# A change to a kernel

A Trainium2 kernel in raw Bass. Each change is traced through the code before it is run; then its result is given, and at the end why.

## The inputs

From the reference program:

~~~python
kernel_name = 'mk_prb_d1_jaxref_r4_c44b06'
~~~

The reference program's inputs, by name, type and shape:

~~~text
L0_attn_x: float32 [2, 2048, 256]
L0_attn_W_Q: float32 [16, 64, 256]
L0_attn_b_Q: float32 [16, 64]
L0_attn_W_K: float32 [16, 64, 256]
L0_attn_b_K: float32 [16, 64]
L0_attn_W_V: float32 [16, 64, 256]
L0_attn_b_V: float32 [16, 64]
L0_attn_W_O: float32 [16, 256, 64]
L0_attn_b_O: float32 [256]
L0_ffn_router_weight: float32 [32, 256]
L0_ffn_e_score_correction_bias: float32 [32]
L0_ffn_gate_up_proj: float32 [32, 256, 256]
L0_ffn_down_proj: float32 [32, 256, 128]
L0_ffn_shared_gate: float32 [512, 256]
L0_ffn_shared_up: float32 [512, 256]
L0_ffn_shared_down: float32 [256, 512]
~~~

## The kernel

This version passes the check below. Parts that the changes do not touch are left out, as marked.

~~~python
from contextlib import ExitStack
import concourse.bass as bass
from concourse import mybir
F32 = mybir.dt.float32
F32R = mybir.dt.float32r
BF16 = mybir.dt.bfloat16
U32 = mybir.dt.uint32
ALU = mybir.AluOpType
ACT = mybir.ActivationFunctionType
AX = mybir.AxisListType
P = 128
B, T, D = 2, 2048, 256
TOK = B * T
NT = TOK // P
DK = D // P
H, DH = 16, 64
E, K = 32, 8
I, SI = 128, 512
CAP = 512
LIMIT, SCALE, EPS = 7.0, 2.5, 1e-5
CH = 512
NC = TOK // CH
TPC = CH // P
NS = T // P
SLOTS = E * CAP
def wait_pos(eng, sem, value):
    if not isinstance(value, int) or value > 0:
        eng.wait_ge(sem, value)
def wait_apart(eng, sem, value, passed):
    if isinstance(value, int):
        wait_pos(eng, sem, value)
    else:
        eng.wait_ge(sem, value)
        eng.sem_inc(passed, 1)
class Memory:
    def __init__(self, nc, stack, tag):
        self.nc, self.stack, self.tag = nc, stack, tag
    def sb(self, name, shape, dt=F32):
        return self.stack.enter_context(self.nc.sbuf_tensor(f"{self.tag}_{name}", shape, dt))
    def ps(self, name, shape, dt=F32):
        return self.stack.enter_context(self.nc.psum_tensor(f"{self.tag}_{name}", shape, dt))
    def sem(self, name):
        return self.stack.enter_context(self.nc.semaphore(f"{self.tag}_{name}"))
    def sems(self, name, n):
        return [self.sem(f"{name}{i}") for i in range(n)]
def project_and_route(nc, io, scr, keep, ahead):
    with ExitStack() as stack:
# ... lines 48 to 51 left out
        xnT = m.sb("xnT", [P, DK, TOK])
        wq = m.sb("wq", [P, DK, H * DH])
        wk = m.sb("wk", [P, DK, H * DH])
        wv = m.sb("wv", [P, DK, H * DH])
        wg = m.sb("wg", [P, DK, SI])
        wu = m.sb("wu", [P, DK, SI])
# ... lines 58 to 60 left out
        bk = m.sb("bk", [P, H // 2])
        bv = m.sb("bv", [P, H * DH])
        bo = m.sb("bo", [P, D])
        eb = m.sb("eb", [P, E])
# ... lines 65 to 133 left out
        XG = NT // 4
        ZR = SLOTS // P // 4
        N_WEIGHTS = 11
        ROUTED = 3
        ZEROS_FIRST = 10
        COUNTS_AT = 7
        EXPERTS_AT = 24
        def qk_units(c):
            for u in range(H):
                yield c * H + u, u, u % 2, u // 2
        @block.sync
        def _(sp):
# ... lines 146 to 159 left out
            def zero_rows(g):
                sp.dma_start(scr["xbuf"].rearrange("(g p r) d -> g p (r d)", p=P, r=4)[g], zeros
                             ).then_inc(zero_stored, 16)
# ... lines 163 to 165 left out
            def store_qk(c):
                for n, u, is_key, pair in qk_units(c):
                    dst = scr["k"].rearrange("(x a) t -> a x t", a=2) if is_key else scr["q"]
                    wait_apart(sp, qk_lo, n + 1, sp_waits)
                    for part, src in ((0, part_hi), (1, part_lo)):
                        sp.dma_start(dst[part, pair * P:(pair + 1) * P, bass.ds(c * CH, CH)],
                                     src[:, u % 4, :].bitcast(F32)).then_inc(qk_stored[u % 4], 16)
                    if isinstance(n, int) and n % 2 and ZEROS_FIRST + n // 2 < ZR:
                        zero_rows(ZEROS_FIRST + n // 2)
            for c in range(ROUTED):
# ... lines 176 to 181 left out
            for t in range(NT):
                if t == EXPERTS_AT:
                    for q in range(2):
                        sp.wait_ge(scattered[q], NT // 2 * K * 16)
                    for e in range(2):
                        load_expert(sp, io, scr, ahead, e, e)
                for half in range(2):
                    n = 2 * t + half
                    wait_apart(sp, v_summed, n + 1, sp_waits)
                    sp.dma_start(scr["v"][half * 8:half * 8 + 8, :, t, :].rearrange("h p c -> p h c"),
                                 v_rows[:, n % 4, :].rearrange("p (h c) -> p h c", c=DH)
                                 ).then_inc(v_stored[n % 4], 16)
            for n in range(4):
# ... lines 195 to 249 left out
        @block.scalar
        def _(act):
            def sigmoid(c):
                act.wait_ge(logits_done, c + 1)
                wait_pos(act, scores_turned, c - 1)
                nc.scalar.activation(score_T[:, c % 2, :], ps[0:E, 6 + c % 2, :], ACT.Sigmoid
                                     ).then_inc(sigmoid_done, 1)
            for c in range(NC):
                for n in (2 * c, 2 * c + 1):
                    act.wait_ge(xt_ready, n + 1)
                    nc.scalar.copy(xnT[:, n % 2, c * CH:(c + 1) * CH], ps[:, n % 4, :]).then_inc(xnT_done, 1)
                if c:
                    sigmoid(c - 1)
            sigmoid(NC - 1)
            for half in range(2):
                act.wait_ge(scores_turned, (half + 1) * NC // 2)
                nc.scalar.copy(score[:, half * 16:half * 16 + 16, :],
                               ps[:, 4 + half, :].rearrange("p (t e) -> p t e", e=E)).then_inc(score_done, 1)
            def qk_high(c):
                for n, u, is_key, pair in qk_units(c):
                    bias = (bk if is_key else bq)[:, pair:pair + 1]
                    act.wait_ge(qk_ready, n + 1)
                    wait_pos(act, qk_stored[u % 4], (c * 4 + u // 4) * 32)
                    nc.scalar.activation(part_hi[:, u % 4, :], ps[:, 4 + u % 4, :], ACT.Identity, bias=bias
                                         ).then_inc(qk_hi, 1)
                    if isinstance(c, int):
                        wait_pos(act, qk_lo, n - 1)
                        nc.scalar.activation(qk_sums[:, u % 2, :], ps[:, 4 + u % 4, :], ACT.Identity, bias=bias
                                             ).then_inc(qk_sum, 1)
            for c in range(ROUTED):
                qk_high(c)
            with act.Fori(0, NC) as c:
                for u in range(4):
                    act.wait_ge(gu_ready, c * 4 + u + 1)
                    nc.scalar.activation(silu_g[:, u % 2, :], ps[:, 2 * (u % 2), :], ACT.Silu
                                         ).then_inc(silu_done, 1)
            with act.Fori(ROUTED, NC) as c:
                qk_high(c)
        @block.vector
        def _(dve):
            nc.vector.memset(zeros, 0.0).then_inc(zero_made, 1)
            for g in range(4):
# ... lines 292 to 302 left out
                for t in tiles:
                    last = nc.vector.tensor_scalar(xn[:, t, :], x_sb[:, t, :], moments[:, t, 0:1],
                                                   rstd[:, t:t + 1], ALU.subtract, ALU.mult)
                    if t % TPC == TPC - 1:
                        last.then_inc(xn_done, 1)
            steps = [0]
            def link(ins):
                steps[0] += 1
                ins.then_inc(route_step, 1)
                dve.wait_ge(route_step, steps[0])
# ... lines 313 to 319 left out
            for t in range(NT):
                last = nc.vector.max(top[:, t, :], key[:, t, :])
            link(last)
            for t in range(NT):
# ... lines 324 to 327 left out
            link(nc.vector.tensor_tensor(mask[:, :, :], ta[:, :, :], key[:, :, :], ALU.not_equal))
            link(nc.vector.tensor_tensor(weight[:, :, :], score[:, :, :], mask[:, :, :], ALU.mult))
            link(nc.vector.tensor_reduce(wsum[:, :], weight[:, :, :], AX.X, ALU.add))
            link(nc.vector.tensor_scalar(wsum[:, :], wsum[:, :], 1e-20, None, ALU.add))
            link(nc.vector.reciprocal(wsum[:, :], wsum[:, :]))
            link(nc.vector.tensor_tensor(weight[:, :, :], weight[:, :, :],
                                         wsum[:, :].unsqueeze(2).to_broadcast([P, NT, E]), ALU.mult))
            nc.vector.tensor_scalar(weight[:, :, :], weight[:, :, :], SCALE, None, ALU.mult)
            dve.wait_ge(counts_done, 1)
            counts = ps[:, 2:4, :].rearrange("p b (t e) -> p (b t) e", e=E)
# ... lines 338 to 347 left out
            link(nc.vector.scalar_tensor_tensor(out=b[:, :, :], in0=a[:, :, :], scalar=float(CAP),
                                                in1=mask[:, :, :], op0=ALU.is_lt, op1=ALU.mult))
            dve.wait_ge(consts_made, 1)
            link(nc.vector.tensor_tensor(a[:, :, :], a[:, :, :], ebase[:, :, :], ALU.add))
            link(nc.vector.tensor_tensor(key[:, :, :], a[:, :, :], b[:, :, :], ALU.mult))
            for t in range(NT):
                last = nc.vector.max(top[:, t, :], key[:, t, :])
            link(last)
            rows = ta[:, 0:K, :].rearrange("p k e -> p (k e)")
            flat = top[:, :, :].rearrange("p t k -> p (t k)")
            link(nc.vector.tensor_scalar(rows, flat, 0.0, spare[:, :], ALU.is_equal, ALU.mult))
            nc.vector.scalar_tensor_tensor(out=keep["index"][:, :, :].rearrange("p t k -> p (t k)"), in0=rows,
                                           scalar=-1.0, in1=flat, op0=ALU.add, op1=ALU.add
                                           ).then_inc(index_done, 1)
            dve.wait_ge(index_done, 1)
            for k in range(K):
                link(nc.vector.tensor_tensor(ta[:, :, :], key[:, :, :],
                                             top[:, :, k:k + 1].to_broadcast([P, NT, E]), ALU.is_equal))
                link(nc.vector.tensor_tensor(tb[:, :, :], ta[:, :, :], weight[:, :, :], ALU.mult))
                nc.vector.tensor_reduce(keep["gain"][:, :, k:k + 1], tb[:, :, :], AX.X, ALU.add)
            def shared(c):
                for u in range(4):
# ... lines 370 to 372 left out
                    nc.vector.tensor_tensor(hid[:, u, :], silu_g[:, u % 2, :], ps[:, 2 * (u % 2) + 1, :],
                                            ALU.mult).then_inc(hid_done, 1)
                dve.wait_ge(down_ready, c + 1)
                wait_pos(dve, base_stored, c * 16)
# ... lines 377 to 385 left out
            with dve.Fori(ROUTED, NC) as c:
                for n, u, is_key, pair in qk_units(c):
                    bias = (bk if is_key else bq)[:, pair:pair + 1]
                    dve.wait_ge(qk_hi, n + 1)
                    nc.vector.scalar_tensor_tensor(out=part_lo[:, u % 4, :], in0=ps[:, 4 + u % 4, :], scalar=bias,
                                                   in1=part_hi[:, u % 4, :].bitcast(F32), op0=ALU.add,
                                                   op1=ALU.subtract).then_inc(qk_lo, 1)
# ... lines 393 to 400 left out
        def _(pe):
            def logits(c):
                pe.wait_ge(xnT_done, 2 * c + 2)
                wait_pos(pe, sigmoid_done, c - 1)
                for k in range(DK):
                    last = nc.tensor.matmul(ps[0:E, 6 + c % 2, :], wr[:, k, :], xnT[:, k, c * CH:(c + 1) * CH],
                                            start=(k == 0), stop=(k == DK - 1))
                last.then_inc(logits_done, 1)
            def turn_scores(c):
                pe.wait_ge(sigmoid_done, c + 1)
                for t in range(c * TPC, (c + 1) * TPC):
                    last = nc.tensor.transpose(ps[:, 4 + t // 16, (t % 16) * E:(t % 16 + 1) * E],
                                               score_T[:, c % 2, t % TPC * P:(t % TPC + 1) * P],
                                               keep["ident"][0:E, 0:E])
                last.then_inc(scores_turned, 1)
# ... lines 416 to 434 left out
            def counts():
                pe.wait_ge(mask_done, 1)
                for h in range(2):
                    nc.tensor.matmul(ps[:, h, :], earlier[:, :], maskb[:, h * 512:(h + 1) * 512],
                                     start=True, stop=True)
                    last = nc.tensor.matmul(ps[:, 2 + h, :], onesb[:, :], maskb[:, h * 512:(h + 1) * 512],
                                            start=True, stop=True)
                last.then_inc(counts_done, 1)
            pe.wait_ge(weights_loaded, N_WEIGHTS * 16)
            pe.wait_ge(score_done, 2)
            def qk(c):
                for n, u, is_key, pair in qk_units(c):
                    w = wk if is_key else wq
                    wait_pos(pe, qk_lo, n - 3)
                    for k in range(DK):
                        last = nc.tensor.matmul(ps[:, 4 + u % 4, :], w[:, k, pair * P:(pair + 1) * P],
                                                xnT[:, k, bass.ds(c * CH, CH)],
                                                start=(k == 0), stop=(k == DK - 1))
                    last.then_inc(qk_ready, 1)
                    if isinstance(c, int) and n == COUNTS_AT:
                        counts()
            def gate_up(c, u):
                wait_pos(pe, hid_done, c * 4 + u - 1)
                for bank, w in ((2 * (u % 2), wg), (2 * (u % 2) + 1, wu)):
                    for k in range(DK):
                        last = nc.tensor.matmul(ps[:, bank, :], w[:, k, u * P:(u + 1) * P],
                                                xnT[:, k, bass.ds(c * CH, CH)],
                                                start=(k == 0), stop=(k == DK - 1))
                last.then_inc(gu_ready, 1)
# ... lines 464 to 488 left out
            for n in range(2 * NT):
                t, half = n // 2, n % 2
                wait_pos(pe, v_summed, n - 3)
                for k in range(DK):
                    last = nc.tensor.matmul(ps[:, n % 4, :], xnT[:, k, t * P:(t + 1) * P],
                                            wv[:, k, half * 512:(half + 1) * 512],
                                            start=(k == 0), stop=(k == DK - 1))
                last.then_inc(v_ready, 1)
def load_expert(sp, io, scr, ahead, e, q):
    sp.dma_start(ahead["xe"][:, q, :, :], scr["xbuf"][bass.ds(e * CAP, CAP), :]
                 .rearrange("(t p) d -> p t d", p=P)).then_inc(ahead["loaded"][q], 16)
    sp.dma_start(ahead["gu"][:, q, :, :], io["gu"][bass.ds(e, 1), :, :, :]
                 .rearrange("a p k o -> p (a k) o")).then_inc(ahead["loaded"][q], 16)
    sp.dma_start(ahead["dn"][:, q, :], io["dn"][bass.ds(e, 1), :, :]
                 .rearrange("a p d -> p (a d)")).then_inc(ahead["loaded"][q], 16)
def run_experts(nc, io, scr, keep, ahead, start):
    with ExitStack() as stack:
        m = Memory(nc, stack, "ex")
        ps = m.ps("ps", [P, 8, CH])
        CT = CAP // P
# ... lines 509 to 531 left out
            def load(i):
                for q in range(2):
                    e = 2 * i + q
                    wait_apart(sp, turned, 2 * i + q - 1, sp_waits)
                    wait_apart(sp, gu_ready, 2 * i + q - 1, sp_waits)
                    wait_apart(sp, dn_kept, 2 * i + q - 1, sp_waits)
                    load_expert(sp, io, scr, ahead, e, q)
# ... lines 539 to 544 left out
        def _(pool):
            def store(i):
                for q in range(2):
                    e = 2 * i + q
                    wait_apart(pool, ye_done, 2 * i + q + 1, pool_waits)
                    pool.dma_start(scr["ye"][bass.ds(e * CAP, CAP), :].rearrange("(t p) d -> p t d", p=P),
                                   ye[:, q, :, :]).then_inc(stored[q], 16)
            with pool.Fori(0, E // 2) as i:
                store(i)
        @block.scalar
        def _(act):
            def turn(i, q):
                n = 2 * i + q
                act.wait_ge(turned, n + 1)
                nc.scalar.copy(xeT[:, q, :, :], ps[:, 0:2, :]).then_inc(xeT_done, 1)
            def down(i, q):
                n = 2 * i + q
                act.wait_ge(down_ready, n + 1)
                wait_pos(act, stored[q], i * 16)
                nc.scalar.copy(ye[:, q, :, :].rearrange("p t d -> p (t d)"),
                               ps[:, 2:4, :].rearrange("p b c -> p (b c)")).then_inc(ye_done, 1)
            def silu(i, q):
                n = 2 * i + q
                act.wait_ge(gate_done, n + 1)
                nc.scalar.activation(silu_g[:, q, :], gate[:, q, :], ACT.Silu).then_inc(silu_done, 1)
            for q in range(2):
                turn(0, q)
                silu(0, q)
            def both(i):
                for q in range(2):
                    turn(i, q)
                    down(i - 1, q)
                    silu(i, q)
            both(1)
            with act.Fori(2, E // 2) as i:
                both(i)
            for q in range(2):
                down(E // 2 - 1, q)
        @block.vector
        def _(dve):
            def hidden(i):
                for q in range(2):
# ... lines 587 to 590 left out
                    nc.vector.tensor_scalar(gate[:, q, :], ps[:, 4 + 2 * q, :], LIMIT, None, ALU.min
                                            ).then_inc(gate_done, 1)
                    nc.vector.tensor_scalar(up[:, q, :], ps[:, 5 + 2 * q, :], LIMIT, -LIMIT, ALU.min, ALU.max
                                            ).then_inc(up_done, 1)
                    dve.wait_ge(up_done, n + 1)
                    dve.wait_ge(silu_done, n + 1)
                    nc.vector.tensor_tensor(hid[:, q, :], silu_g[:, q, :], up[:, q, :], ALU.mult
                                            ).then_inc(hid_done, 1)
            hidden(0)
            with dve.Fori(1, E // 2) as i:
                hidden(i)
        @block.tensor
        def _(pe):
            def turn(i, q):
                pe.wait_ge(loaded[q], i * 48 + 48)
                wait_pos(pe, xeT_done, 2 * i + q)
                for k in range(DK):
                    for t in range(CT):
                        last = nc.tensor.transpose(ps[:, k, t * P:(t + 1) * P],
                                                   xe[:, q, t, k * P:(k + 1) * P], keep["ident"][:, :])
                last.then_inc(turned, 1)
            def gate_up(i, q):
                n = 2 * i + q
                pe.wait_ge(xeT_done, n + 1)
                wait_pos(pe, up_done, n - 1)
                for side in range(2):
                    for k in range(DK):
                        last = nc.tensor.matmul(ps[:, 4 + 2 * q + side, :], gu[:, q, k, side * I:(side + 1) * I],
                                                xeT[:, q, k, :], start=(k == 0), stop=(k == DK - 1))
                last.then_inc(gu_ready, 1)
            def down(i, q):
                n = 2 * i + q
                pe.wait_ge(hid_done, n + 1)
                pe.wait_ge(dn_kept, n + 1)
                wait_pos(pe, ye_done, n)
                for t in range(CT):
                    last = nc.tensor.matmul(ps[:, 2 + t // 2, (t % 2) * D:(t % 2 + 1) * D],
                                            hid[:, q, t * P:(t + 1) * P], dn_old[:, q, :], start=True, stop=True)
                last.then_inc(down_ready, 1)
            for q in range(2):
                turn(0, q)
                gate_up(0, q)
            def both(i):
                for q in range(2):
                    turn(i, q)
                    down(i - 1, q)
                    gate_up(i, q)
            both(1)
            with pe.Fori(2, E // 2) as i:
                both(i)
            for q in range(2):
                down(E // 2 - 1, q)
GT = 4
TILES = T // P
GROUPS = TILES // GT
QD = P // 32
MOVED = 14
TURNED = NS - MOVED
PV_LAG = 2 * GT + 1
OUT_LAG = 3 * GT + 2
LAST = OUT_LAG + TILES
PV_PLACES = ((12, 16), (0, 4), (4, 8), (8, 12))
FETCHED = {2: (0, 2), 6: (2, 5), 10: (5, 8)}
SCALED = {6: (0, 2), 10: (2, 5), 14: (5, 8)}
ADDED = {8: (0, 2), 12: (2, 5), 15: (5, 8)}
RING = 4
FIRST_TILES = (14, 15, 13, 12)
ACROSS = (0, 2, 1, 3)
EARLY = ((0, 2), (4, 6))
LATE = (2, 4)
PV_BANK, TURN_BANK = 6, 7
def load_q(sp, scr, start, b, h, g):
    for part, dst in ((0, start["q_hh"]), (1, start["q_ll"])):
        src = scr["q"][part, bass.ds(h * DH, DH), b * T + g * CH:b * T + (g + 1) * CH]
        sp.dma_start(dst[:, g % 2, :].bitcast(F32), src.unsqueeze(1).to_broadcast([DH, 2, CH])
                     ).then_inc(start["q_loaded"][g % 2], 16)
def load_k(sp, scr, start, b, h, side, part):
    keys = slice(part * T // 2, (part + 1) * T // 2)
    sp.dma_start(start["k_hl"][:, side, keys].bitcast(F32),
                 scr["k"][bass.ds(h * P, P), b * T + part * T // 2:b * T + (part + 1) * T // 2]
                 ).then_inc(start["k_loaded"][side], 16)
def attend(nc, io, scr, keep, ahead, start):
    with ExitStack() as stack:
        m = Memory(nc, stack, "at")
        ps = m.ps("ps", [P, 8, CH])
        q_hh, q_ll, k_hl, q_loaded, k_loaded = (start[name] for name in ("q_hh", "q_ll", "k_hl",
                                                                         "q_loaded", "k_loaded"))
        v = m.sb("v", [P, NS, DH])
        wo = ahead["dn"]
        oT = ahead["xe"][:, 0, :, :].rearrange("p t d -> p (t d)").rearrange("p (g c) -> p g c", c=CH)
        prob = m.sb("prob", [P, 2, T])
        blocks = m.sb("blocks", [P, 2, QD, GT, MOVED, 32])
        moved = m.sb("moved", [P, 2, QD, GT, MOVED, 32])
        turned_sb = m.sb("turned_sb", [P, 2, TURNED, QD, GT, 32])
        acc = start["acc"]
        half_max = m.sb("half_max", [P, 2, 2])
        neg_max = m.sb("neg_max", [P, 2])
        half_sum = m.sb("half_sum", [P, TILES, 2])
        total = m.sb("total", [P, TILES])
        inv = m.sb("inv", [P, TILES])
        g_index = m.sb("g_index", [P, K], U32)
        g_gain = m.sb("g_gain", [P, K])
        rows_first = ahead["gu"][:, :, :, :].rearrange("p q k o -> p (q k) o")
        rows_last = ahead["xe"][:, 1, :, :]
        scaled_sb = m.sb("scaled", [P, RING, D])
        v_loaded = m.sems("v_loaded", GT)
        wo_loaded = m.sems("wo_loaded", 2)
        early_scored = m.sem("early_scored")
        late_scored = m.sem("late_scored")
        max_step = m.sem("max_step")
        max_done = m.sem("max_done")
        early_exp = m.sem("early_exp")
        late_exp = m.sem("late_exp")
        blocks_done = m.sem("blocks_done")
        exchanged = m.sems("exchanged", 2)
        diag_done = m.sem("diag_done")
        turned = m.sem("turned")
        copied = m.sem("copied")
        pv_done = m.sem("pv_done")
        oT_done = m.sem("oT_done")
        sum_step = m.sem("sum_step")
        inv_done = m.sem("inv_done")
        projected = m.sem("projected")
        scaled = m.sem("scaled")
        added = m.sem("added")
        base_loaded = m.sems("base_loaded", 4)
        first_stored = m.sems("first_stored", 4)
        out_stored = m.sem("out_stored")
        g_staged = m.sem("g_staged")
        gathered = m.sems("gathered", 3)
        g_scaled = m.sem("g_scaled")
        g_added = m.sem("g_added")
        sp_waits, pool_waits, act_waits = m.sem("sp_waits"), m.sem("pool_waits"), m.sem("act_waits")
        block = stack.enter_context(nc.Block())
        def slots(b, h):
            single = isinstance(h, tuple) and len(h) == 1
            i, u = (0, 0) if single else h if isinstance(h, tuple) else (0, h)
            h = h[0] if single else 2 * i + u
            head = b * H + h
            pair, side = b * (H // 2) + i + u // 2, u % 2
            opens = b == 0 and isinstance(h, int) and h == 0
            for s in range(LAST if b == B - 1 and isinstance(h, int) and h == H - 1 else TILES):
                tile = head * TILES + s
                back = [(s - 1) // GT, (s - PV_LAG) // GT, (s - OUT_LAG) // GT]
                turn = not opens or s >= 1
                pv = not opens or s >= PV_LAG
                out = not opens or s >= OUT_LAG
                yield dict(
                    s=s, h=h, head=head, tile=tile, scores=s < TILES, side=side, pair=pair,
                    out_side=1 - side if s < OUT_LAG else side, out_pair=pair - 1 if s < OUT_LAG and not side else pair,
                    diag=(head * GROUPS + (s - 5) // GT, (s - 5) // GT % 2, (s - 5) % GT)
                    if (not opens or s >= 5) and s < TILES + 5 and (s - 5) % GT < 2 else None,
                    turn=(head * GROUPS + back[0], back[0] % 2, (s - 1) % GT) if turn and s <= TILES else None,
                    late=(not opens or s >= 2) and s <= TILES + 1,
                    pv=(head * GROUPS + back[1], back[1] % GROUPS, (s - PV_LAG) % GT)
                    if pv and s < PV_LAG + TILES else None,
                    out=(head * GROUPS + back[2], back[2] % GROUPS, (s - OUT_LAG) % GT, s < OUT_LAG)
                    if out and s < OUT_LAG + TILES else None)
        def over_heads(eng, body):
            for b in range(B):
                for s in slots(b, 0):
                    body(b, 0, s)
                with nc.Fori(0, H // 2 - 1, engines=[eng.engine], hint_back_edge=True) as i:
                    for u in (1, 2):
                        for s in slots(b, (i, u)):
                            body(b, (i, u), s)
                for s in slots(b, H - 1):
                    body(b, H - 1, s)
        def over_single_heads(eng, body):
            for b in range(B):
                for s in slots(b, 0):
                    body(b, 0, s)
                with nc.Fori(1, H - 1, engines=[eng.engine], hint_back_edge=True) as h:
                    for s in slots(b, (h,)):
                        body(b, (h,), s)
                for s in slots(b, H - 1):
                    body(b, H - 1, s)
        def exchanges(head, g):
            return (head * (GROUPS // 2) + g // 2 + 1) * (QD * (QD - 1) * 16)
        @block.sync
        def _(sp):
            def next_q(b, h, g):
                group = (b * H + h) * GROUPS + g
                wait_apart(sp, late_scored, GT * (group - 1), sp_waits)
                load_q(sp, scr, start, b, h, g)
            def next_k(b, h, side, part):
                wait_apart(sp, late_scored, (b * H + h - 1) * TILES, sp_waits)
                load_k(sp, scr, start, b, h, side, part)
            def load_v(b, h, place):
                wait_apart(sp, pv_done, GT * ((b * H + h) * GROUPS - 1) + place + 1, sp_waits)
                first, end = PV_PLACES[place]
                sp.dma_start(v[:, first:end, :],
                             scr["v"][bass.ds(h, 1), :, b * NS + first:b * NS + end, :]
                             .rearrange("a p t c -> p (a t) c")).then_inc(v_loaded[place], 16)
            def load_wo(b, h, side):
                wait_apart(sp, projected, (b * H + h - 1) * TILES + 1, sp_waits)
                sp.dma_start(wo[:, side, :], io["wo"][bass.ds(h, 1), :, :].rearrange("a p d -> p (a d)")
                             ).then_inc(wo_loaded[side], 16)
            def exchange(b, h, g):
                group = (b * H + h) * GROUPS + g
                wait_apart(sp, pv_done, GT * (group - 1), sp_waits)
                wait_apart(sp, blocks_done, GT * (group + 1), sp_waits)
                for turn in range(1, QD):
                    for r, c in zip(ACROSS, ACROSS[turn:] + ACROSS[:turn]):
                        sp.dma_start(moved[c * 32:(c + 1) * 32, g % 2, r, :, :, :],
                                     blocks[r * 32:(r + 1) * 32, g % 2, c, :, :, :]
                                     ).then_inc(exchanged[g % 2], 16)
            def load_base(b, q):
                tiles = slice(q * GT, (q + 1) * GT)
                if b:
                    sp.wait_ge(first_stored[q], 16)
                elif q == GROUPS // 2:
                    for side in range(2):
                        sp.wait_ge(start["ye_stored"][side], E // 2 * 16)
                sp.dma_start(acc[:, tiles, :], scr["base"][:, b * TILES + q * GT:b * TILES + (q + 1) * GT, :]
                             ).then_inc(base_loaded[q], 16)
            def store_first(q):
                sp.wait_ge(added, (H - 1) * TILES + (q + 1) * GT)
                sp.dma_start(io["out"][q * GT * P:(q + 1) * GT * P, :].rearrange("(t p) d -> p t d", p=P),
                             acc[:, q * GT:(q + 1) * GT, :]).then_inc(first_stored[q], 16)
            def renew(b, h, step):
                if not isinstance(h, int) or h > 0:
                    return
                if b == 0:
                    load_base(0, step)
                if b == 1:
                    store_first(step)
                    if step:
                        load_base(1, step - 1)
                    if step == GROUPS - 1:
                        load_base(1, step)
            def store_out(b):
                for t in range(TILES):
                    sp.wait_ge(added, ((b + 1) * H - 1) * TILES + t + 1)
                    sp.dma_start(io["out"][(b * TILES + t) * P:(b * TILES + t + 1) * P, :], acc[:, t, :]
                                 ).then_inc(out_stored, 16)
            def head_loads(b, h, side, before, following):
# ... lines 828 to 835 left out
                load_wo(b, h, side)
                for place in range(1, GT):
                    load_v(b, h, place)
                next_q(b, h, 3)
                if following is not None:
# ... lines 841 to 848 left out
            for b in range(B):
                head_loads(b, 0, 0, (b - 1, H - 1) if b else None, (b, 1))
                with sp.Fori(0, H // 2 - 1) as i:
                    for u in (1, 2):
                        head_loads(b, 2 * i + u, u % 2, (b, 2 * i + u - 1), (b, 2 * i + u + 1))
                head_loads(b, H - 1, 1, (b, H - 2), (b + 1, 0) if b + 1 < B else None)
            exchange(B - 1, H - 1, GROUPS - 1)
            store_out(B - 1)
# ... lines 857 to 859 left out
        def row(k):
            return rows_first[:, k, :] if k < K // 2 else rows_last[:, k - K // 2, :]
        def wait_gathered(eng, n, slot, passed):
            first, end = FETCHED[slot]
            wait_apart(eng, gathered[slot // GT], n * (end - first) * 16 + (end - first) * 16, passed)
        @block.gpsimd
        def _(pool):
            def fetch(b, s):
                h, n = s["h"], s["head"]
                first, end = FETCHED[s["s"]]
                if first == 0:
                    tile = b * TILES + h
                    nc.gpsimd.tensor_copy(g_index[:, :], keep["index"][:, bass.ds(tile, 1), :]
                                          .rearrange("p a k -> p (a k)"))
                    nc.gpsimd.tensor_copy(g_gain[:, :], keep["gain"][:, bass.ds(tile, 1), :]
                                          .rearrange("p a k -> p (a k)")).then_inc(g_staged, 1)
                    wait_apart(pool, g_staged, n + 1, pool_waits)
# ... lines 877 to 881 left out
            def routed(b, s):
                h, n = s["h"], s["head"]
                first, end = ADDED[s["s"]]
                into = acc[:, bass.ds(h, 1), :].rearrange("p a d -> p (a d)")
                for k in range(first, end):
                    wait_apart(pool, g_scaled, n * K + k + 1, pool_waits)
                    nc.gpsimd.tensor_tensor(into, into, row(k), ALU.add).then_inc(g_added, 1)
                    wait_apart(pool, g_added, n * K + k + 1, pool_waits)
            def diagonal(group, parity, half):
                wait_apart(pool, blocks_done, GT * (group + 1), pool_waits)
                wait_apart(pool, pv_done, GT * (group - 1), pool_waits)
                for r in (2 * half, 2 * half + 1):
                    nc.gpsimd.tensor_copy(moved[r * 32:(r + 1) * 32, parity, r, :, :, :],
                                          blocks[r * 32:(r + 1) * 32, parity, r, :, :, :]).then_inc(diag_done, 1)
                wait_apart(pool, diag_done, QD * group + 2 * half + 2, pool_waits)
            def body(b, h, s):
                i = s["s"]
                if i == 0 and isinstance(h, tuple):
                    for q in range(GROUPS):
                        pool.wait_ge(base_loaded[q], 16 * (b + 1))
                if s["out"]:
                    group, g, j, behind = s["out"]
                    n, t = group * GT + j, g * GT + j
                    if h == 0 and not behind:
                        pool.wait_ge(base_loaded[t // GT], 16 * (b + 1))
                    wait_apart(pool, scaled, n + 1, pool_waits)
                    nc.gpsimd.tensor_tensor(acc[:, t, :], acc[:, t, :], scaled_sb[:, t % RING, :], ALU.add
                                            ).then_inc(added, 1)
                    wait_apart(pool, added, n + 1, pool_waits)
                if h == 0 and i in ADDED:
                    pool.wait_ge(base_loaded[0], 16 * (b + 1))
                if s["pv"] and s["pv"][2] == 0:
                    group, g, _ = s["pv"]
                    tiles = slice(g * GT, (g + 1) * GT)
                    wait_apart(pool, early_exp, GT * (group + 1), pool_waits)
                    nc.gpsimd.tensor_tensor(total[:, tiles], half_sum[:, tiles, 0], half_sum[:, tiles, 1], ALU.add
                                            ).then_inc(sum_step, 1)
                    wait_apart(pool, sum_step, group + 1, pool_waits)
                if i - 3 in FETCHED:
                    wait_gathered(pool, s["head"], i - 3, pool_waits)
                if s["diag"]:
                    diagonal(*s["diag"])
                if i in FETCHED:
                    fetch(b, s)
                if i in ADDED:
                    routed(b, s)
            for q in range(2):
                pool.wait_ge(start["ye_stored"][q], E // 2 * 16)
            over_single_heads(pool, body)
        @block.tensor
        def _(pe):
            def score(s, half):
                i, head, tile = s["s"], s["head"], s["tile"]
                g, j, side = i // GT, i % GT, s["side"]
                if half == 0:
                    if j == 0:
                        pe.wait_ge(q_loaded[g % 2], 32 * (head * 2 + g // 2) + 32)
                    if i == 0:
                        pe.wait_ge(k_loaded[side], 32 * s["pair"] + 32)
                    wait_pos(pe, early_exp, tile - 1)
                    banks, done = EARLY[i % 2], early_scored
                else:
                    wait_pos(pe, late_exp, tile)
                    banks, done = LATE, late_scored
                for u, bank in enumerate(range(*banks)):
                    c = 2 * half + u
                    for q, first in ((q_hh, True), (q_ll, False)):
                        last = nc.tensor.matmul(ps[:, bank, :], q[:, g % 2, j * P:(j + 1) * P],
                                                k_hl[:, side, c * CH:(c + 1) * CH],
                                                start=first, stop=not first)
                last.then_inc(done, 1)
            def transpose(s):
                tile = s["tile"] - 2
                pe.wait_ge(late_exp, tile + 1)
                wait_pos(pe, copied, tile)
                if s["out"]:
                    wait_pos(pe, scaled, s["out"][0] * GT + s["out"][2])
                for j in range(TURNED):
                    t = MOVED + j
                    last = nc.tensor.transpose(ps[:, TURN_BANK, j * P:(j + 1) * P],
                                               prob[:, s["s"] % 2, t * P:(t + 1) * P], keep["ident"][:, :])
                last.then_inc(turned, 1)
            def times_v(s):
                group, g, place = s["pv"]
                parity = g % 2
                tiles = range(*PV_PLACES[place])
                if place == 0:
                    tiles = FIRST_TILES
                    pe.wait_ge(copied, GT * (group + 1))
                    wait_pos(pe, oT_done, group)
                pe.wait_ge(v_loaded[place], 16 * (s["head"] + (1 if s["s"] >= PV_LAG else 0)))
                for n, t in enumerate(tiles):
                    if place == 0 and n == 2:
                        pe.wait_ge(diag_done, QD * (group + 1))
                        pe.wait_ge(exchanged[parity], exchanges(s["head"] - (1 if s["s"] < PV_LAG else 0), g))
                    side = t % 2 * DH
                    p_T = moved[:, parity, :, :, t, :] if t < MOVED else turned_sb[:, parity, t - MOVED, :, :, :]
                    last = nc.tensor.matmul(ps[side:side + DH, PV_BANK, :], v[:, t, :], p_T,
                                            start=(place == 0 and n < 2),
                                            stop=(place == GT - 1 and n >= len(tiles) - 2))
                last.then_inc(pv_done, 1)
            def project(s):
                group, g, j, behind = s["out"]
                n = group * GT + j
                if j == 0:
                    pe.wait_ge(oT_done, group + 1)
                    pe.wait_ge(wo_loaded[s["out_side"]], 16 * s["out_pair"] + 16)
                wait_pos(pe, scaled, n)
                if s["late"]:
                    pe.wait_ge(copied, s["tile"] - 1)
                for side in (0, DH):
                    last = nc.tensor.matmul(ps[side:side + DH, TURN_BANK, 0:D],
                                            oT[:, g % 2, j * P + side:j * P + side + DH], wo[:, s["out_side"], :],
                                            start=True, stop=True)
                last.then_inc(projected, 1)
            def body(b, h, s):
                if s["late"]:
                    transpose(s)
                if s["scores"]:
                    score(s, 0)
                    score(s, 1)
                if s["out"]:
                    project(s)
                if s["pv"]:
                    times_v(s)
            over_heads(pe, body)
        @block.scalar
        def _(act):
            def take(s):
                group, parity, j = s["turn"]
                act.wait_ge(turned, s["tile"])
                wait_pos(act, pv_done, GT * (group - 2) + 1)
                nc.scalar.copy(turned_sb[:, parity, :, :, j, :],
                               ps[:, TURN_BANK, 0:TURNED * P].rearrange("p (t r c) -> p t r c", r=QD, c=32)).then_inc(copied, 1)
            def exponent(s, half):
                i, tile = s["s"], s["tile"]
                wait_pos(act, blocks_done, tile - 1)
                if half == 1:
                    act.wait_ge(max_done, tile + 1)
                    wait_pos(act, turned, tile - 1)
                    banks, done = LATE, late_exp
                else:
                    banks, done = EARLY[i % 2], early_exp
                nc.scalar.activation(prob[:, i % 2, half * 1024:(half + 1) * 1024],
                                     ps[:, banks[0]:banks[1], :].rearrange("p b c -> p (b c)"),
                                     ACT.Exp, bias=neg_max[:, i % 2:i % 2 + 1], scale=DH ** -0.5,
                                     accum_out=half_sum[:, i % TILES, half:half + 1]).then_inc(done, 1)
            def scale_out(s):
                group, g, j, _ = s["out"]
                n, t = group * GT + j, g * GT + j
                act.wait_ge(projected, n + 1)
                if j == 0:
                    act.wait_ge(inv_done, group + 1)
                wait_pos(act, added, n + 1 - (RING if s["s"] >= 2 else 2))
                nc.scalar.activation(scaled_sb[:, t % RING, :], ps[:, TURN_BANK, 0:D], ACT.Identity,
                                     scale=inv[:, t:t + 1]).then_inc(scaled, 1)
            def body(b, h, s):
                if s["out"]:
                    scale_out(s)
                if s["scores"]:
                    exponent(s, 1)
                if s["turn"]:
                    take(s)
                if s["scores"]:
                    exponent(s, 0)
                if s["pv"] and s["pv"][2] == GT - 1:
                    group, g, _ = s["pv"]
                    act.wait_ge(pv_done, GT * (group + 1))
                    wait_pos(act, projected, GT * (group - 1) + 1)
                    nc.scalar.copy(oT[:, g % 2, :].rearrange("p (j r c) -> p r j c", r=QD, c=32),
                                   ps[:, PV_BANK, :].rearrange("p (r j c) -> p r j c", j=GT, c=32)
                                   ).then_inc(oT_done, 1)
                if s["s"] in SCALED:
                    first, end = SCALED[s["s"]]
                    wait_gathered(act, s["head"], s["s"] - 4, act_waits)
                    for k in range(first, end):
                        nc.scalar.activation(row(k), row(k), ACT.Identity, scale=g_gain[:, k:k + 1]
                                             ).then_inc(g_scaled, 1)
            over_single_heads(act, body)
        @block.vector
        def _(dve):
            def maximum(s, half):
                i, tile = s["s"], s["tile"]
                dve.wait_ge(late_scored if half else early_scored, tile + 1)
                banks = LATE if half else EARLY[i % 2]
                nc.vector.tensor_reduce(half_max[:, i % 2, half:half + 1], ps[:, banks[0]:banks[1], :],
                                        AX.XY, ALU.max).then_inc(max_step, 1)
                if half == 1:
                    dve.wait_ge(max_step, 2 * tile + 2)
                    wait_pos(dve, early_exp, tile - 1)
                    nc.vector.tensor_scalar(neg_max[:, i % 2:i % 2 + 1], half_max[:, i % 2, 0:1],
                                            half_max[:, i % 2, 1:2], -(DH ** -0.5), ALU.max, ALU.mult
                                            ).then_inc(max_done, 1)
            def turn_blocks(s):
                group, parity, j = s["turn"]
                g = (s["s"] - 1) // GT % GROUPS
                back = 1 if s["s"] == 0 else 0
                dve.wait_ge(early_exp, s["tile"])
                if j == 0:
                    wait_pos(dve, exchanged[parity], exchanges(s["head"] - back, g) - QD * (QD - 1) * 16)
                    wait_pos(dve, diag_done, QD * (group - 1))
                nc.vector.transpose(blocks[:, parity, :, j, :, :].rearrange("p c t k -> p t c k"),
                                    prob[:, (s["s"] - 1) % 2, 0:MOVED * P].rearrange("p (t c k) -> p t c k", c=QD, k=32)
                                    ).then_inc(blocks_done, 1)
            def body(b, h, s):
                if s["scores"]:
                    maximum(s, 0)
                    maximum(s, 1)
                if s["turn"]:
                    turn_blocks(s)
                if s["pv"] and s["pv"][2] == 3:
                    group, g, _ = s["pv"]
                    tiles = slice(g * GT, (g + 1) * GT)
                    dve.wait_ge(sum_step, group + 1)
                    nc.vector.reciprocal(inv[:, tiles], total[:, tiles]).then_inc(inv_done, 1)
            over_single_heads(dve, body)
def build(nc, io):
    scr = {
        "xbuf": nc.dram_tensor("xbuf", (SLOTS, D), F32, kind="Internal").ap(),
        "ye": nc.dram_tensor("ye", (SLOTS + P, D), F32, kind="Internal").ap(),
        "q": nc.dram_tensor("q_parts", (2, H * DH, TOK), F32, kind="Internal").ap(),
        "k": nc.dram_tensor("k_parts", (H * P, TOK), F32, kind="Internal").ap(),
        "v": nc.dram_tensor("v_rows", (H, P, NT, DH), F32, kind="Internal").ap(),
        "base": nc.dram_tensor("base", (P, NT, D), F32, kind="Internal").ap(),
    }
    with ExitStack() as stack:
        m = Memory(nc, stack, "keep")
        keep = {
            "ident": m.sb("ident", [P, P]),
            "index": m.sb("index", [P, NT, K], U32),
            "gain": m.sb("gain", [P, NT, K]),
        }
        with ExitStack() as across:
            n = Memory(nc, across, "ahead")
            ahead = {
                "xe": n.sb("xe", [P, 2, CAP // P, D]),
                "gu": n.sb("gu", [P, 2, DK, 2 * I]),
                "dn": n.sb("dn", [P, 2, D]),
                "loaded": n.sems("loaded", 2),
            }
            project_and_route(nc, io, scr, keep, ahead)
            start = {
                "q_hh": n.sb("q_hh", [P, 2, CH], F32R),
                "q_ll": n.sb("q_ll", [P, 2, CH], F32R),
                "k_hl": n.sb("k_hl", [P, 2, T], F32R),
                "q_loaded": n.sems("q_loaded", 2),
                "acc": n.sb("acc", [P, TILES, D]),
                "ye_stored": n.sems("ye_stored", 2),
# ... lines 1130 to 1133 left out
def kernel(**inputs):
# ... lines 1135 to 1138 left out
    def halves(w):
        return w.T.reshape(DK, P, -1).transpose(1, 0, 2)
    wo = a["L0_attn_W_O"].transpose(0, 2, 1)
    gu = a["L0_ffn_gate_up_proj"].transpose(0, 2, 1).reshape(E, DK, P, 2 * I)
    laid = {
        "x": a["L0_attn_x"].reshape(TOK, D),
        "wq": halves(a["L0_attn_W_Q"].reshape(H * DH, D)),
        "wk": halves(a["L0_attn_W_K"].reshape(H * DH, D)),
        "wv": halves(a["L0_attn_W_V"].reshape(H * DH, D)),
        "bq": a["L0_attn_b_Q"].reshape(H // 2, P).T,
        "bk": a["L0_attn_b_K"].reshape(H // 2, P).T,
        "bv": a["L0_attn_b_V"].reshape(H * DH),
        "bo": a["L0_attn_b_O"],
        "wo": np.concatenate([wo, wo], axis=1),
# ... lines 1153 to 1162 left out
    for name, v in laid.items():
        v = np.ascontiguousarray(v)
        arrays[f"in_{name}"] = v
        io[name] = nc.dram_tensor(f"in_{name}", v.shape, mybir.dt.from_np(v.dtype), kind="ExternalInput").ap()
    io["out"] = nc.dram_tensor("out", (TOK, D), F32, kind="ExternalOutput").ap()
# ... lines 1168 to 1171 left out
~~~

## The check

Each version is built for the chip and then run in the instruction-level simulator with its race detector on. The run must end, and the outputs must be finite and agree with the reference within bounds. A version can fail by a data race, a semaphore race, a deadlock, NaN or inf, wrong values, a read of memory that it has not written, or a refusal by the build. The simulator fills memory that was never written with NaN and refuses most reads of bytes that still belong to an earlier tile.

## Change 1, to the kernel above

~~~diff
--- before.py
+++ after.py
@@ -644,7 +644,7 @@
 TILES = T // P
 GROUPS = TILES // GT
 QD = P // 32
-MOVED = 14
+MOVED = 15
 TURNED = NS - MOVED
 PV_LAG = 2 * GT + 1
 OUT_LAG = 3 * GT + 2
@@ -685,6 +685,8 @@
         acc = start["acc"]
         half_max = m.sb("half_max", [P, 2, 2])
         neg_max = m.sb("neg_max", [P, 2])
+        neg_early = m.sb("neg_early", [P, 2])
+        excess = m.sb("excess", [P, 2])
         half_sum = m.sb("half_sum", [P, TILES, 2])
         total = m.sb("total", [P, TILES])
         inv = m.sb("inv", [P, TILES])
@@ -698,7 +700,7 @@
         early_scored = m.sem("early_scored")
         late_scored = m.sem("late_scored")
         max_step = m.sem("max_step")
-        max_done = m.sem("max_done")
+        join_step = m.sem("join_step")
         early_exp = m.sem("early_exp")
         late_exp = m.sem("late_exp")
         blocks_done = m.sem("blocks_done")
@@ -1017,7 +1019,7 @@
                 i, tile = s["s"], s["tile"]
                 wait_pos(act, blocks_done, tile - 1)
                 if half == 1:
-                    act.wait_ge(max_done, tile + 1)
+                    act.wait_ge(join_step, 3 * tile + 3)
                     wait_pos(act, turned, tile - 1)
                     banks, done = LATE, late_exp
                 else:
@@ -1026,6 +1028,20 @@
                                      ps[:, banks[0]:banks[1], :].rearrange("p b c -> p (b c)"),
                                      ACT.Exp, bias=neg_max[:, i % 2:i % 2 + 1], scale=DH ** -0.5,
                                      accum_out=half_sum[:, i % TILES, half:half + 1]).then_inc(done, 1)
+            def scale_early_max(s):
+                i, tile = s["s"], s["tile"]
+                act.wait_ge(max_step, 2 * tile + 1)
+                nc.scalar.activation(neg_early[:, i % 2:i % 2 + 1], half_max[:, i % 2, 0:1], ACT.Identity,
+                                     scale=DH ** -0.5).then_inc(join_step, 1)
+            def join_max(s):
+                i, tile = s["s"], s["tile"]
+                act.wait_ge(join_step, 3 * tile + 1)
+                act.wait_ge(max_step, 2 * tile + 2)
+                nc.scalar.activation(excess[:, i % 2:i % 2 + 1], half_max[:, i % 2, 1:2], ACT.Relu,
+                                     bias=neg_early[:, i % 2:i % 2 + 1], scale=DH ** -0.5).then_inc(join_step, 1)
+                act.wait_ge(join_step, 3 * tile + 2)
+                nc.scalar.activation(neg_max[:, i % 2:i % 2 + 1], excess[:, i % 2:i % 2 + 1], ACT.Identity,
+                                     bias=neg_early[:, i % 2:i % 2 + 1], scale=-1.0).then_inc(join_step, 1)
             def scale_out(s):
                 group, g, j, _ = s["out"]
                 n, t = group * GT + j, g * GT + j
@@ -1036,9 +1052,12 @@
                 nc.scalar.activation(scaled_sb[:, t % RING, :], ps[:, TURN_BANK, 0:D], ACT.Identity,
                                      scale=inv[:, t:t + 1]).then_inc(scaled, 1)
             def body(b, h, s):
+                if s["scores"]:
+                    scale_early_max(s)
                 if s["out"]:
                     scale_out(s)
                 if s["scores"]:
+                    join_max(s)
                     exponent(s, 1)
                 if s["turn"]:
                     take(s)
@@ -1064,14 +1083,12 @@
                 i, tile = s["s"], s["tile"]
                 dve.wait_ge(late_scored if half else early_scored, tile + 1)
                 banks = LATE if half else EARLY[i % 2]
+                if half == 0:
+                    wait_pos(dve, join_step, 3 * (tile - 2) + 1)
+                else:
+                    wait_pos(dve, join_step, 3 * (tile - 2) + 2)
                 nc.vector.tensor_reduce(half_max[:, i % 2, half:half + 1], ps[:, banks[0]:banks[1], :],
-                                        AX.XY, ALU.max).then_inc(max_step, 1)
-                if half == 1:
-                    dve.wait_ge(max_step, 2 * tile + 2)
-                    wait_pos(dve, early_exp, tile - 1)
-                    nc.vector.tensor_scalar(neg_max[:, i % 2:i % 2 + 1], half_max[:, i % 2, 0:1],
-                                            half_max[:, i % 2, 1:2], -(DH ** -0.5), ALU.max, ALU.mult
-                                            ).then_inc(max_done, 1)
+                                        AX.XY, ALU.max, negate=(half == 0)).then_inc(max_step, 1)
             def turn_blocks(s):
                 group, parity, j = s["turn"]
                 g = (s["s"] - 1) // GT % GROUPS
~~~

### Trace

1. The diff, in order.
   - `MOVED` goes from 14 to 15, so `TURNED` goes from 2 to 1. This resizes `blocks`, `moved` and `turned_sb`, and changes which tiles of `prob` go through the DVE/DMA path and which go through PE transposes into bank 7.
   - New SBUF tensors `neg_early` and `excess`, `[P, 2]` each.
   - Semaphore `max_done` becomes `join_step`.
   - The wait in `exponent(s, 1)` becomes `join_step >= 3 * tile + 3`.
   - New ACT helpers `scale_early_max` and `join_max` (three increments of `join_step` per tile).
   - ACT `body` calls them before `scale_out` and before `exponent(s, 1)`.
   - DVE `maximum` gains waits on `join_step`, uses `negate=(half == 0)`, and loses the `tensor_scalar` into `neg_max`.

2. Space, in bytes per partition. `keep` is 512 + 1024 + 1024 = 2560. `ahead` is 8192 + 4096 + 2048 = 14336. `start` is 4096 + 4096 + 16384 + 16384 = 40960. In `attend`: `v` 4096, `prob` 16384, `blocks` 15 × 4096 = 61440, `moved` 61440, `turned_sb` 4096, `scaled` 4096, and small tensors about 360. The total is 209768. The Trainium skill's SBUF page leaves about 208 KiB, which is 212992. About 3 KiB remain, so padding of the small tensors fits. The printed tensors close this; lines 1130 to 1133 are left out.

3. The new maximum, as arithmetic. Half 0 stores −m0. `neg_early` = −m0·c, with c = `DH ** -0.5`. `excess` = relu(c·m1 − c·m0). `neg_max` = −excess − c·m0 = −c·max(m0, m1). This is the former value up to rounding, so the numbers hold.

4. Is each `join_step` count reachable and ordered? Tile 0: `scale_early_max` waits `max_step >= 1` and raises `join_step` to 1; `join_max` waits 1 and `max_step >= 2`, raises it to 2, waits 2, raises it to 3; `exponent` waits 3. Tile 5: 16, 17, 18 after `max_step` 11 and 12. Last tile 511: 1534, 1535, 1536. Only ACT increments `join_step` and only DVE increments `max_step`, each in program order. ACT is strict FIFO, and each dependent read of `neg_early`, `excess` and `neg_max` has a wait on its writer. No semaphore ambiguity appears.

5. Overwrites of the small tensors. `half_max[:, i % 2, 0]` is read by `scale_early_max` of tile − 2; DVE waits `3 * (tile - 2) + 1`. Column 1 is read by the first part of `join_max`; DVE waits `3 * (tile - 2) + 2`. For tile 2 these are 1 and 2, which are exactly the completions of tile 0's readers. `neg_early` and `excess` are reused two tiles later, after ACT itself has waited for 3t+3. `neg_max` is read by `exponent(s, 0)` on the same engine, two slots before the rewrite; PE's scores for the next same-parity tile also wait `early_exp`, and `max_step` comes through those scores: early scores of tile t need `early_exp >= t - 1`, which is tile t−2's early exp. That closes the removed DVE wait.

6. Does moving `scale_early_max` ahead of `scale_out` form a cycle? PE runs `transpose(s)`, both `score` halves, then `project(s)`. `max_step` 2t+1 needs only `score(s, 0)`, which waits `early_exp >= tile - 1`. `score(s, 1)` waits `late_exp >= tile`, from the preceding slot. `scale_out(s)` then waits for `project(s)`, whose `scaled` count belongs to the preceding output. DVE runs `maximum` before `turn_blocks(s)`, and `exponent(s, 1)` needs `blocks_done >= tile - 1`, from slot s−1. No cycle is found.

7. PSUM reads. The reduce of a bank pair finishes before `join_max`, hence before ACT's exp of the same banks, and PE rewrites them only after `late_exp` or `early_exp`. ACT and DVE do not meet on these banks. In bank 7, the transpose now writes columns 0 to 127, and `take` reads the same 128.

8. Now the tile split. `turned_sb` holds only t = 15, and t = 14 comes from `moved`. `turn_blocks` covers `prob[..., 0:1920]` and writes all fifteen `t` of `blocks`; `exchange` and `diagonal` copy all of them. `early_exp` follows `late_exp` on ACT, so the second-half columns are complete before the DVE transpose.

9. How does `times_v` reach tile 14? `FIRST_TILES = (14, 15, 13, 12)` is not changed. At place 0, n = 0 has t = 14, and `p_T = moved[:, parity, :, :, t, :] if t < MOVED` now picks `moved`. The waits on its writers sit under `if place == 0 and n == 2:`, namely `diag_done >= QD * (group + 1)` and `exchanged[parity]`. The matmul for n = 0 is issued before both. With `MOVED = 14`, tiles 14 and 15 both came from `turned_sb`, which `copied >= GT * (group + 1)` covers; that wait says nothing about `moved`.

10. Could another wait order it? Take group 0, place 0, slot 9. Its exchange DMAs are issued by SP after `blocks_done >= 4`. Their increments go to `exchanged[0]`, waited on by PE at n == 2 and by DVE in `turn_blocks` for group 2, j = 0, which is also slot 9; its target is 2 × 192 − 192 = 192, the full group 0. Does PE at slot 9 depend on that DVE instruction, which raises `blocks_done` to 9? `score` at slot 9 needs `late_exp >= 9`, tile 8's late exp, which waited `blocks_done >= 7`. `early_exp >= 8` reaches no further. `copied` needs only `turned`. `v_loaded` shows that the loads landed; the Trainium skill's DMA page says completion is not FIFO per issuing engine. `oT_done` and `pv_done` concern earlier groups. Nothing orders the DMA writes before the read.

11. The pattern repeats for each group. In group 5, DVE's wait for its exchange comes with `turn_blocks` of group 7, in the same slot as this place-0 matmul, again too late to cover it. In the last group, 127, PE again waits at n == 2 only. Parts of `head_loads` are left out, but `exchange` itself as printed contains no wait on `exchanged`, and no SP wait would gate this PE read other than through `v_loaded`. In time, the DMAs may well have landed by slot 9, so values could be right; the missing ordering remains.

12. Forecast. The new maximum chain, the space and the slots close. The fault is PE's read of `moved[..., 14, :]` ahead of the `exchanged` and `diag_done` waits, present on every schedule as an unordered pair. A race detector should report it at the first place-0 matmul of group 0; stale or unwritten bytes are only a possible later effect.

Verdict before the run: it fails with a data race (chance of passing: 4 in 100).

### Result

The version failed with a data race.

~~~text
RaceCondition: Single-core race (core 0)
READ(at_moved) without proper synchronization with prior op WRITE(at_moved) that updates at_exchanged0 to 16, but this READ only waited on at_exchanged0 >= 0. The prior op is SDMA packets on HWDGE queue of SP (qSPDynamicHW) engines 0,1,2,3,4,5,6,7,8,9,10,11,12,13,14,15 (#483 on engine 0).
Prior Instruction I-3116 :  SP DMACopy wait:S[at_blocks_done]>=4 out=[dt.float32@at_moved_set+983040:[[15360, 32], [1, 1920]]] in=[dt.float32@at_blocks_set+3840:[[15360, 32], [1, 1920]]] queue=qSPDynamicHW mode=Copy oob_is_err=True cce_op=AluOpType.bypass single_packet=False ant_dge_precooked=False  update:S[at_exchanged0]+=16
Current Instruction I-5860 :  PE Matmult wait:S[at_v_loaded0]>=16 out=[dt.float32@at_ps_set+3072:[[4096, 64], [1, 512]]] in=[dt.float32@at_moved_set+448:[[15360, 128], [480, 16], [1, 32]], dt.float32@at_v_set+896:[[1024, 128], [1, 64]]] start_tensor_calc=True stop_tensor_calc=False tile_size=(128, 64) tile_position=(0, 0) 
~~~

## Trying a fix

Step 9 found it: I-5860 reads `at_moved` from element 448, which is 14 × 32, tile 14, before PE waits on `at_exchanged0`. `MOVED = 15` set it off. A repair must issue tile 15 first and wait before tile 14, keeping one `turned_sb` matmul ahead of the wait.

~~~diff
--- before.py
+++ after.py
@@ -655,5 +655,5 @@
 ADDED = {8: (0, 2), 12: (2, 5), 15: (5, 8)}
 RING = 4
-FIRST_TILES = (14, 15, 13, 12)
+FIRST_TILES = (15, 14, 13, 12)
 ACROSS = (0, 2, 1, 3)
 EARLY = ((0, 2), (4, 6))
@@ -974,5 +974,5 @@
                 pe.wait_ge(v_loaded[place], 16 * (s["head"] + (1 if s["s"] >= PV_LAG else 0)))
                 for n, t in enumerate(tiles):
-                    if place == 0 and n == 2:
+                    if place == 0 and n == TURNED:
                         pe.wait_ge(diag_done, QD * (group + 1))
                         pe.wait_ge(exchanged[parity], exchanges(s["head"] - (1 if s["s"] < PV_LAG else 0), g))
~~~

`TURNED` is 1, so both waits now precede every read of `moved`, and tile 15 remains covered by `copied`. The first two matmuls still open the two sides of `PV_BANK`, each with `start` set, in swapped order. No semaphore count or space changes, and PE waits in the same slot, so no new cycle arises. The run had stopped early; the remaining risk is a hidden fault in the new maximum, chiefly the effect of `negate`. Chance of passing: 85 in 100.

The patched version passed the check.

The run confirms that the race is gone and that nothing else in the change fails the check, though the patched version was not run on a chip. It cures the fault; both hunks were tested only together. One matmul, not two, now precedes the waits, and with `TURNED` at 1 no more can, since every other tile comes from `moved`. "A repair must issue tile 15 first" is too strong: both waits before n = 0 would also order every read.

## Why change 1 failed

The deciding rule, that a read of what a DMA wrote is safe once it is ordered after the DMA's full completion count, is in the Trainium skill's page on DMA; the message shows that this read was ordered after none of that count (`only waited on at_exchanged0 >= 0`), and step 10 found no other order. Before the change, `MOVED = 14` sent both tiles 14 and 15 to `turned_sb`, which the `copied` wait covers, so two matmuls could stand ahead of the waits under `n == 2`. A chip is exposed too: the matmul could read bytes that have not landed. Not run there.

The trace in hindsight. Step 9 decided it, and step 10 showed that no other wait orders the pair; the race came at the first place-0 matmul of group 0, as step 12 predicted.

Step 6 is false in "`max_step` 2t+1 needs only `score(s, 0)`": `maximum` also waits `join_step` 3(t−2)+1, and the DVE queue holds the preceding `turn_blocks` first.

Step 10's "`copied` needs only `turned`" is false in the same way: the ACT queue holds `exponent(s, 1)` before `take(s)`, and from group 2 on `take` also waits on `pv_done`. For `copied` >= 4 this reaches only `blocks_done` >= 3, so the conclusion of step 10 stands.

Step 11 is false in "no SP wait would gate this PE read other than through `v_loaded`": PE also waits on the SP loads `q_loaded`, `k_loaded` and `wo_loaded`, though no printed SP line waits on `exchanged`.

The pass of the patched version settles the doubts of steps 2 to 7 for the simulator. Step 11's remark on `head_loads` rested on left-out lines.

To carry over. When a constant that splits tiles between two source buffers changes, check every hard-coded tile order and wait position against the new split, so that each tile's read still follows the wait for the buffer it now comes from.
